# A change to a kernel

A Trainium2 kernel in raw Bass. Each change is traced through the code before it is run; then its result is given, and at the end why.

## The inputs

The reference program's inputs, by name, type and shape:

~~~text
x: float32 [16, 100, 256]
ctx_768: float32 [16, 361, 192]
mask_BxS2_bk0: bool [16, 361]
g_xattn: float32 [4]
g_ffn: float32 [4]
L0_xattn_ln_x_g: float32 [192]
L0_xattn_ln_x_b: float32 [192]
L0_xattn_ln_l_g: float32 [256]
L0_xattn_ln_l_b: float32 [256]
L0_xattn_qn_g: float32 [64]
L0_xattn_kn_g: float32 [64]
L0_xattn_Wq: float32 [256, 256]
L0_xattn_Wkv: float32 [512, 192]
L0_xattn_Wlkv: float32 [512, 256]
L0_xattn_Wo: float32 [256, 256]
L0_xattn_bo: float32 [256]
L0_ffn_router_w: float32 [256, 8]
L0_ffn_router_b: float32 [8]
L0_ffn_w1: float32 [8, 256, 2048]
L0_ffn_b1: float32 [8, 2048]
L0_ffn_w2: float32 [8, 1024, 256]
L0_ffn_b2: float32 [8, 256]
L1_xattn_Wq: float32 [256, 512]
L1_xattn_Wk: float32 [192, 512]
L1_xattn_Wv: float32 [192, 512]
L1_xattn_Wo: float32 [512, 256]
L1_xattn_bo: float32 [256]
L1_ffn_Ws1: float32 [256, 128]
L1_ffn_Ws2: float32 [128, 256]
L1_ffn_W1: float32 [8, 256, 128]
L1_ffn_W2: float32 [8, 128, 256]
L1_ffn_Wr: float32 [256, 8]
L2_xattn_Wq: float32 [256, 256]
L2_xattn_Wk: float32 [256, 192]
L2_xattn_Wv: float32 [256, 192]
L2_xattn_Wo: float32 [256, 256]
L2_xattn_bo: float32 [256]
L2_ffn_gate_w: float32 [8, 256]
L2_ffn_weight: float32 [8, 256, 256]
L3_xattn_ln1_g: float32 [256]
L3_xattn_ln1_b: float32 [256]
L3_xattn_ln2_g: float32 [192]
L3_xattn_ln2_b: float32 [192]
L3_xattn_Wq: float32 [256, 256]
L3_xattn_bq: float32 [256]
L3_xattn_Wk: float32 [192, 256]
L3_xattn_bk: float32 [256]
L3_xattn_Wv: float32 [192, 256]
L3_xattn_bv: float32 [256]
L3_xattn_Wo: float32 [256, 256]
L3_xattn_bo: float32 [256]
L3_ffn_slot_init: float32 [64, 256]
L3_ffn_w1: float32 [512, 128]
L3_ffn_b1: float32 [128]
L3_ffn_w2: float32 [128, 64]
L3_ffn_b2: float32 [64]
L3_ffn_tau: float32 [1]
L3_ffn_Wih: float32 [768, 256]
L3_ffn_Whh: float32 [768, 256]
L3_ffn_bih: float32 [768]
L3_ffn_bhh: float32 [768]
L3_ffn_wq: float32 [256, 64]
L3_ffn_bq: float32 [64]
L3_ffn_wk: float32 [256, 64]
L3_ffn_bk: float32 [64]
L3_ffn_wv: float32 [256, 256]
L3_ffn_bv: float32 [256]
L3_ffn_ln_g: float32 [256]
L3_ffn_ln_b: float32 [256]
L3_ffn_wvp: float32 [256, 256]
L3_ffn_bvp: float32 [256]
L3_ffn_wo: float32 [256, 256]
L3_ffn_bo: float32 [256]
~~~

## The kernel

This version passes the check below. Parts that the changes do not touch are left out, as marked.

~~~python
from contextlib import ExitStack
import concourse.bass as bass
from concourse import mybir
ALU = mybir.AluOpType
ACT = mybir.ActivationFunctionType
F32 = mybir.dt.float32
U8 = mybir.dt.uint8
U32 = mybir.dt.uint32
I32 = mybir.dt.int32
AXX = mybir.AxisListType.X
B, T, D = 16, 100, 256
NC, DC = 361, 192
P = 128
NCH = 3
LAST = NC - (NCH - 1) * P
NKP = NCH * P
CW = (P, DC - P)
LN_EPS = 1e-5
FAR = -1.0e30
HEADS = (4, 8, 4, 1)
HWID = (64, 64, 64, 256)
# ... lines 22 to 32 stand in the diff
E0, HID0 = 8, 1024
TILES0 = (B * T - E0) // P + E0
STEPS0 = -(-B * T // P)
# ... lines 36 to 41 stand in the diff
class Named:
    def __init__(self, **by_name):
        self.by_name = by_name
    def __getattr__(self, name):
        return self.by_name[name]
def signals(nc, ctx, phase, names):
    return Named(**{n: ctx.enter_context(nc.semaphore(f"{phase}_{n}")) for n in names.split()})
class Signal:
    def __init__(self, sem, before):
        self.sem, self.before = sem, before
# ... lines 52 to 58 stand in the diff
    counts.update(ctx_in0=16 * B, ctx_in1=16 * B, mask_in0=8 * B * (L == 0), mask_in1=8 * B * (L == 0), cleared=1)
    return counts
def wait_for(eng, signal, count):
    if isinstance(count, int) and count <= 0:
        return
    eng.wait_ge(signal.sem, signal.before + count)
def apart(eng):
    eng.nop(nofuse=True)
def wait_count(eng, sem, count):
    if isinstance(count, int) and count <= 0:
        return
    eng.wait_ge(sem, count)
def pipelined(eng, prepare, attend, finish, n=B):
    prepare(0, 0)
    attend(0, 0, True)
    attend(1, 1, True)
    with eng.Fori(1, n // 2 - 1) as i:
        attend(2 * i, 0, True)
        attend(2 * i + 1, 1, True)
# ... lines 78 to 80 left out
def in_turn(eng, one, n=B):
    one(0, 0)
    one(1, 1)
    with eng.Fori(1, n // 2) as i:
        one(2 * i, 0)
        one(2 * i + 1, 1)
def flamingo_kernel(nc, a, out, last_phase=99):
    ctx = ExitStack()
    with ctx:
# ... lines 90 to 93 left out
        X = sb("X", [P, B, D])
        ident = sb("ident", [P, P])
        gates = sb("gates", [P, 8])
        neg_half = sb("neg_half", [P, 32])
# ... lines 98 to 130 left out
        def row(phase, name):
            n = a[name].shape[0]
            w = sb(name, [P, n])
            loads.append((phase, w[:, :], a[name].rearrange("(o n) -> o n", o=1).broadcast_to([P, n])))
# ... lines 135 to 166 left out
        start = signals(nc, ctx, "start", "x_loaded consts gates gates_done neg_half scaled zeros")
# ... lines 168 to 175 left out
        for L in range(4):
            before = {n: sum(raised_by_attention(k)[n] for k in range(L) if 2 * k in BUILT) for n in raised_by_attention(0)}
            at.append(Named(**{n: Signal(sem, before[n]) for n, sem in shared.by_name.items()}))
        mx0 = signals(nc, ctx, "routed", "ln_x rstd_x x_turned x_copied logits route "
                      "xr_copied ranks places zeroed scattered rows_in0 rows_in1 w1_in0 w1_in1 w2_in0 w2_in1 rows_turned rows_copied value gate sigmoid hidden out "
                      "y_copied y_stored0 y_stored1 gathered resid")
        mx1 = signals(nc, ctx, "squared", "ln_x rstd_x x_turned x_copied logits route exped ones hidden relu squared masked "
                      "h_turned h_copied out resid")
        mx2 = signals(nc, ctx, "linear", "ln_x rstd_x x_turned x_copied logits route exped out combined resid")
        mx3 = signals(nc, ctx, "slots", "w_in consts const_sums ln_x rstd_x x_turned x_copied hidden gelu logits picked "
# ... lines 186 to 196 left out
        QK = [area.take(5, D) for _ in range(2)]
        QKsq = area.take(5, D)
# ... lines 199 to 211 left out
        ss = [area.take(20) for _ in range(2)]
        rr = [area.take(20) for _ in range(2)]
# ... lines 214 to 290 left out
        for dst, n in ((Sbih, "bih"), (Sbhh, "bhh"), (Sb2, "b2"), (Sbv, "bv"), (Sbvp, "bvp"), (Sbo, "bo"), (TAU[:, 0:1], "tau")):
            src = a["F3_" + n]
            slot_loads.append((dst, src.rearrange("(o n) -> o n", o=1).broadcast_to([P, src.shape[0]])))
# ... lines 294 to 309 left out
        def _(sp):
            sp.dma_start(X[0:T, :, :], a["x"].rearrange("b t d -> t b d")).then_inc(start.x_loaded, 16)
            sp.dma_start(ident[:, :], a["ident"]).then_inc(start.consts, 16)
            sp.dma_start(gates[:, :], a["gates"].rearrange("(o n) -> o n", o=1).broadcast_to([P, 8])).then_inc(start.gates, 16)
# ... lines 314 to 317 left out
            sp.dma_start(sorted_x.rearrange("(i p) d -> p i d", p=P),
                         zeros[:, :].rearrange("p (o d) -> p o d", o=1).broadcast_to([P, TILES0, D])).then_inc(mx0.zeroed, 16)
# ... lines 320 to 323 left out
            def attention(L):
# ... lines 325 to 328 left out
                def load(t, j):
                    bt = bass.ds(t, 1)
                    if L in (0, 3):
                        wait_for(sp, s.ln_ctx, 10 * (t - 1))
# ... lines 333 to 340 left out
                        if L == 0:
                            wait_for(sp, s.mask_row, t - 1)
                            apart(sp)
                            sp.dma_start(M8[j][0:T, :], a["mask"][bt, :].broadcast_to([T, NC])
                                         ).then_inc((s.mask_in0, s.mask_in1)[j].sem, 16)
                    else:
                        wait_for(sp, s.proj, STEPS[L] * (t - 1))
# ... lines 348 to 357 left out
                with sp.Fori(1, B // 2) as i:
                    load(2 * i, 0)
                    load(2 * i + 1, 1)
            def routed_experts():
# ... lines 362 to 366 left out
                def load(i, j):
# ... lines 368 to 376 left out
                    if isinstance(i, int) and i == 0:
# ... lines 378 to 383 left out
                    sp.dma_start(B2[j][:, :], a["F0_b2"][one, :].broadcast_to([P, D])).then_inc((s.w2_in0, s.w2_in1)[j], 16)
# ... lines 385 to 391 left out
                with sp.Fori(1, TILES0 // 2) as i:
# ... lines 393 to 410 left out
                    sp.dma_start(dst, src).then_inc(mx3.w_in, 16)
            for p in phases:
                if p % 2 == 0:
                    attention(p // 2)
                else:
                    (routed_experts, squared_experts, linear_experts, slot_mixer)[p // 2]()
            begin(sp, None)
            for p in range(8):
                if n_loads[p]:
                    sp.wait_ge(loaded[p], 16 * n_loads[p])
            sp.dma_start(out.rearrange("b t d -> t b d"), X[0:T, :, :]).then_inc(stored, 16)
            sp.wait_ge(stored, 16)
        @block.gpsimd
        def _(pool):
            nc.gpsimd.memset(zeros[:, :], 0.0).then_inc(start.zeros, 1)
            nc.gpsimd.memset(ones[:, :], 1.0).then_inc(start.zeros, 1)
            nc.gpsimd.memset(neg_half[:, :], -0.5).then_inc(start.neg_half, 1)
            pool.wait_ge(start.neg_half, 1)
# ... lines 429 to 452 stand in the diff
                pool.wait_ge(s.ln_x, 2 * B + 1)
                nc.gpsimd.tensor_tensor(Frs[0:T, :], Frs[0:T, :], neg_half[0:T, 0:B], ALU.pow).then_inc(s.rstd_x, 1)
                if last:
                    end(pool)
            def routed_experts():
                s = mx0
                rstd_x(s, 1, last=False)
                pool.wait_ge(s.places, PLACED)
                pool.wait_ge(s.zeroed, 16)
                for t in range(B):
                    nc.gpsimd.indirect_dma_start(sorted_x, bass.IndirectOffsetOnAxis(PI[0:T, t:t + 1], 0), XR0[0:T, t, :],
                                                 None).then_inc(s.scattered, 16)
                pool.wait_ge(s.scattered, 16 * B)
                pool.wait_ge(s.y_stored0, 8 * TILES0)
                pool.wait_ge(s.y_stored1, 8 * TILES0)
                for t in range(B):
                    nc.gpsimd.indirect_dma_start(XR0[0:T, t, :], None, sorted_y,
                                                 bass.IndirectOffsetOnAxis(PI[0:T, t:t + 1], 0)).then_inc(s.gathered, 16)
# ... lines 471 to 475 left out
            def slot_mixer():
                s = mx3
                rstd_x(s, 7, last=False)
                def one(u, k):
                    pool.wait_ge(s.y_stats, 4 * (u + 1))
                    nc.gpsimd.tensor_tensor(pair[k].yrs[:, :], pair[k].yrs[:, :], neg_half[:, 0:1], ALU.pow
                                            ).then_inc(s.rstd_y, 1)
                with pool.Fori(0, B // 4) as i:
# ... lines 484 to 492 left out
        def _(act):
# ... lines 494 to 498 left out
            def attention(L):
                s = at[L]
                H, W, NK = HEADS[L], HWID[L], KEYS[L]
                scale = float(W) ** -0.5
# ... lines 503 to 508 left out
                def step(t, j, n):
                    src = J_bank[(j * STEPS[L] + n) % 2]
                    wait_for(act, s.proj, STEPS[L] * t + n + 1)
                    kind = n
                    if L == 0:
# ... lines 514 to 521 left out
                        elif n in (3, 4, 5, 6):
                            nc.scalar.copy(QK[j][:, n - 3, :], src[:, 0:D])
                            ins = nc.scalar.copy(vv(0, j)[:, n - 3, :], src[:, D:2 * D])
                        elif n == 7:
                            ins = nc.scalar.copy(QK[j][0:T, 4, :], src[0:T, 0:D])
# ... lines 527 to 564 left out
                    ins.then_inc(s.copied.sem, 1)
                def exp(t, j, h):
                    n = H * t + h
                    k = (H * j + h) % 2
# ... lines 569 to 579 left out
                def prepare(t, j):
                    for n in range(STEPS[L]):
                        step(t, j, n)
                def attend(t, j, more):
                    exp(t, j, 0)
                    if H > 1:
                        exp(t, j, 1)
                    if not (isinstance(t, int) and t == 0):
                        o_copy(t - 1, 1 - j)
                    for h in range(H):
                        if more:
                            for n in GROUPS[L][h]:
                                step(t + 1, 1 - j, n)
                        if h + 2 < H:
                            exp(t, j, h + 2)
                pipelined(act, prepare, attend, o_copy)
# ... lines 596 to 603 left out
            def routed_experts():
# ... lines 605 to 607 left out
                in_turn(act, lambda t, j: x_copy(s, t, j))
# ... lines 609 to 612 left out
                def tile(i, j, more):
# ... lines 614 to 619 left out
                    if more:
# ... lines 621 to 623 left out
            def squared_experts():
# ... lines 625 to 631 left out
                def prepare(t, j):
                    x_copy(s, t, j)
                    exp_difference(s, 9, t, j)
                    for g in range(3):
                        hidden(t, j, g)
                def attend(t, j, more):
                    if more:
                        prepare(t + 1, 1 - j)
                pipelined(act, prepare, attend, lambda t, j: None)
                end(act)
            def linear_experts():
                s = mx2
                begin(act, 5)
                def prepare(t, j):
                    x_copy(s, t, j)
                    exp_difference(s, 11, t, j)
                in_turn(act, prepare)
                end(act)
            def slot_mixer():
# ... lines 651 to 653 left out
                def prepare(t, j):
                    x_copy(s, t, j)
                def attend(t, j, more):
                    act.wait_ge(s.hidden, t + 1)
                    if isinstance(t, int) and t == 0:
                        act.wait_ge(s.consts, 9)
                    nc.scalar.activation(HG[j][:, :], bank[1 + j][:, 0:T], ACT.Gelu, bias=Sb1[:, 0:1]).then_inc(s.gelu, 1)
                    if more:
                        prepare(t + 1, 1 - j)
                pipelined(act, prepare, attend, lambda t, j: None)
# ... lines 664 to 706 left out
                with act.Fori(0, B // 4) as i:
# ... lines 708 to 717 left out
        def _(dve):
            dve.wait_ge(start.gates_done, 1)
            dve.wait_ge(start.x_loaded, 16)
            def attention(L):
                s = at[L]
                H, W, NK, CH = HEADS[L], HWID[L], KEYS[L], CHUNKS[L]
                begin(dve, 2 * L)
                for j in range(2):
                    if L in (0, 3):
                        nc.vector.memset(C[j][96:P, NCH - 1, :], 0.0)
                    if L == 0:
                        nc.vector.memset(XT[j][:, :, T:P], 0.0)
                        nc.vector.memset(QK[j][96:P, 4, :], 1.0)
# ... lines 731 to 740 left out
                def ln_ctx_stats(t, j):
                    wait_for(dve, (s.ctx_in0, s.ctx_in1)[j], 32 * (t // 2 + 1))
                    b = 10 * t
                    for c in range(NCH):
                        nc.vector.bn_stats(st6[j][:, c, :], C[j][:, c, :]).then_inc(s.ln_ctx.sem, 1)
                    wait_for(dve, s.ln_ctx, b + 3)
                    apart(dve)
                    for c in range(NCH):
                        nc.vector.bn_aggr(mv[j][:, c, :], st6[j][:, c, :]).then_inc(s.ln_ctx.sem, 1)
                    wait_for(dve, s.ln_ctx, b + 6)
                    nc.vector.tensor_scalar(rs[j][:, 0:3], mv[j][:, 0:3, 1], LN_EPS, None, ALU.add).then_inc(s.ln_ctx.sem, 1)
                def ln_ctx_norm(t, j):
                    wait_for(dve, s.rstd_ctx, t + 1)
                    for c in range(NCH):
                        nc.vector.tensor_scalar(CNorm[j][:, c, :], C[j][:, c, :], mv[j][:, c, 0:1], rs[j][:, c:c + 1],
                                                ALU.subtract, ALU.mult).then_inc(s.ln_ctx.sem, 1)
                def ln_x(t, j, k):
                    b = 4 * (NORMS[L] * t + k)
                    src = X[0:T, bass.ds(t, 1), :] if k == 0 else XN[j][0:T, :]
                    dst = XN[j] if k == 0 else XN2[j]
                    if k:
                        wait_for(dve, s.ln_x, b)
                    nc.vector.bn_stats(st6[j][0:T, 3, :], src).then_inc(s.ln_x.sem, 1)
                    wait_for(dve, s.ln_x, b + 1)
                    apart(dve)
                    nc.vector.bn_aggr(mv[j][0:T, 3, :], st6[j][0:T, 3, :]).then_inc(s.ln_x.sem, 1)
                    wait_for(dve, s.ln_x, b + 2)
                    nc.vector.tensor_scalar(rs[j][0:T, 3:4], mv[j][0:T, 3, 1:2], LN_EPS, None, ALU.add).then_inc(s.ln_x.sem, 1)
                def ln_x_norm(t, j, k):
                    src = X[0:T, bass.ds(t, 1), :] if k == 0 else XN[j][0:T, :]
                    dst = XN[j] if k == 0 else XN2[j]
                    wait_for(dve, s.rstd_x, NORMS[L] * t + k + 1)
                    nc.vector.tensor_scalar(dst[0:T, :], src, mv[j][0:T, 3, 0:1], rs[j][0:T, 3:4],
                                            ALU.subtract, ALU.mult).then_inc(s.ln_x.sem, 1)
                def mask_row(t, j):
                    wait_for(dve, (s.mask_in0, s.mask_in1)[j], 16 * (t // 2 + 1))
# ... lines 777 to 797 stand in the diff
                    wait_for(dve, s.scores, n + 1)
                    if L == 0:
                        if h == 0:
                            wait_for(dve, s.mask_row, t + 1)
                        sc = S_bank[k][0:T, 0:NK]
                        apart(dve)
                        nc.vector.tensor_tensor_reduce(out=sc, in0=sc, in1=MR[j][0:T, :, :].rearrange("p c n -> p (c n)"),
                                                       scale=1.0, scalar=-3.0e38, op0=ALU.add, op1=ALU.max,
                                                       accum_out=pmax[k][0:T, :]).then_inc(s.maxed.sem, 1)
                        wait_for(dve, s.maxed, 2 * n + 1)
                        nc.vector.tensor_scalar(nmax[k][0:T, :], pmax[k][0:T, :], -1.0, None, ALU.mult).then_inc(s.maxed.sem, 1)
                    else:
                        nc.vector.tensor_reduce(nmax[k][0:T, :], S_bank[k][0:T, 0:NK], axis=AXX, op=ALU.max,
                                                negate=True).then_inc(s.maxed.sem, 1)
                def probs_copy(t, j, h):
                    n = H * t + h
                    k = (H * j + h) % 2
                    wait_for(dve, s.probs_turned, n + 1)
                    wait_for(dve, s.pv, n - 1)
                    nc.vector.tensor_copy(PT[k][:, 0:CH, :], PT_bank[k][:, 0:CH * T].rearrange("p (c t) -> p c t", c=CH)
                                          ).then_inc(s.probs_copied.sem, 1)
                def o_scale(t, j):
                    wait_for(dve, s.pv, H * (t + 1))
                    wait_for(dve, s.o_turned, t)
                    nc.vector.reciprocal(rinv[0:T, 0:H], rsum[j][0:T, 0:H]).then_inc(s.o_scaled.sem, 1)
                    wait_for(dve, s.o_scaled, 2 * t + 1)
                    if H == 1:
                        nc.vector.scalar_tensor_tensor(O[0:T, 0:W], O_bank[0:T, 0:W], rinv[0:T, 0:1], bv3[0:T, :],
                                                       ALU.mult, ALU.add).then_inc(s.o_scaled.sem, 1)
                    else:
                        nc.vector.tensor_tensor(O[0:T, 0:H * W].rearrange("p (h w) -> p h w", h=H),
                                                O_bank[0:T, 0:H * W].rearrange("p (h w) -> p h w", h=H),
                                                rinv[0:T, 0:H].rearrange("p (h o) -> p h o", o=1).broadcast_to([T, H, W]),
                                                ALU.mult).then_inc(s.o_scaled.sem, 1)
                def residual(t, j):
                    wait_for(dve, s.out, t + 1)
                    nc.vector.tensor_tensor(RO[0:T, :], R_bank[0:T, 0:D], bo[L][0:T, :], ALU.add).then_inc(s.resid.sem, 1)
                    wait_for(dve, s.resid, 2 * t + 1)
                    xt = X[0:T, bass.ds(t, 1), :].rearrange("p o d -> p (o d)")
                    nc.vector.scalar_tensor_tensor(xt, RO[0:T, :], gates[0:T, L:L + 1], xt, ALU.mult, ALU.add
                                                   ).then_inc(s.resid.sem, 1)
                def norms(t, j):
                    if L in (0, 3):
                        ln_ctx_stats(t, j)
# ... lines 842 to 874 stand in the diff
            def x_stats(s):
                for t in range(B):
                    nc.vector.bn_stats(Fst6[0:T, t, :], X[0:T, t, :]).then_inc(s.ln_x, 1)
                dve.wait_ge(s.ln_x, B)
                for t in range(B):
                    nc.vector.bn_aggr(Fmv[0:T, t, :], Fst6[0:T, t, :]).then_inc(s.ln_x, 1)
                dve.wait_ge(s.ln_x, 2 * B)
                nc.vector.tensor_scalar(Frs[0:T, :], Fmv[0:T, :, 1], LN_EPS, None, ALU.add).then_inc(s.ln_x, 1)
                dve.wait_ge(s.rstd_x, 1)
            def x_norm(s, t, j):
                wait_count(dve, s.x_turned, t - 1)
                nc.vector.tensor_scalar(FX[j][0:T, :], X[0:T, bass.ds(t, 1), :].rearrange("p o d -> p (o d)"),
                                        Fmv[0:T, bass.ds(t, 1), 0:1].rearrange("p o n -> p (o n)"),
                                        Frs[0:T, bass.ds(t, 1)], ALU.subtract, ALU.mult).then_inc(s.ln_x, 1)
            def choose(s, n, t, j, bias=None):
                b = n * t
                dve.wait_ge(s.logits, t + 1)
                if bias is None:
# ... lines 893 to 910 left out
            def routed_experts():
# ... lines 912 to 915 left out
                def prepare(t, j):
                    x_norm(s, t, j)
                    dve.wait_ge(s.ln_x, 2 * B + 1 + t + 1)
                    nc.vector.tensor_copy(XR0[0:T, bass.ds(t, 1), :].rearrange("p o d -> p (o d)"), FX[j][0:T, :]
                                          ).then_inc(s.xr_copied, 1)
                def attend(t, j, more):
                    if more:
                        prepare(t + 1, 1 - j)
# ... lines 924 to 926 left out
                pipelined(dve, prepare, attend, lambda t, j: None)
# ... lines 928 to 936 left out
                nc.vector.tensor_tensor(OH[0:T, :, :], iota[0:T, :].rearrange("p (o e) -> p o e", o=1).broadcast_to([T, B, E0]),
                                        I1[0:T, :].rearrange("p (b o) -> p b o", o=1).broadcast_to([T, B, E0]),
                                        ALU.is_equal).then_inc(s.route, 1)
                def wide(v, dims):
                    return v.broadcast_to([P, *dims])
# ... lines 942 to 957 left out
                nc.vector.reduce_sum(NT[0][:, :], GT[:, :, :], axis=AXX).then_inc(s.places, 1)
# ... lines 959 to 973 left out
                nc.vector.reduce_sum(TX[0][:, :], TE[:, :, :], axis=AXX).then_inc(s.places, 1)
                nc.vector.tensor_scalar(NT[2][:, :], NT[1][:, :], float(P), None, ALU.mult).then_inc(s.places, 1)
# ... lines 976 to 979 left out
                nc.vector.tensor_tensor(PLACE[0:T, :, :], PLACE[0:T, :, :],
                                        NT[2][0:T, :].rearrange("p (o e) -> p o e", o=1).broadcast_to([T, B, E0]),
# ... lines 982 to 984 left out
                nc.vector.tensor_tensor(PLACE[0:T, :, :], PLACE[0:T, :, :], OH[0:T, :, :], ALU.mult).then_inc(s.places, 1)
                dve.wait_ge(s.places, 27)
                nc.vector.reduce_sum(PF[0:T, :], PLACE[0:T, :, :], axis=AXX).then_inc(s.places, 1)
# ... lines 988 to 990 left out
                def tile(i, j):
                    for f in range(HID0 // P):
# ... lines 993 to 997 left out
                        nc.vector.scalar_tensor_tensor(AC[:, f, :], bank[4 + f % 2][:, 0:P], B1[j][:, f:f + 1],
                                                       SG[f % 2][:, :], ALU.add, ALU.mult).then_inc(s.hidden, 1)
# ... lines 1000 to 1002 left out
                in_turn(dve, tile, TILES0)
                dve.wait_ge(s.gathered, 16 * B)
                nc.vector.scalar_tensor_tensor(X[0:T, :, :], XR0[0:T, :, :], gates[0:T, 4:5], X[0:T, :, :], ALU.mult, ALU.add
                                               ).then_inc(s.resid, 1)
                end(dve)
            def squared_experts():
# ... lines 1009 to 1016 left out
                def route(t, j):
# ... lines 1018 to 1021 left out
                    nc.vector.tensor_scalar(WF[j][0:T, 1:9], iota[0:T, :], IF[j][0:T, 0:1], ED[j][0:T, 4:5],
                                            ALU.is_equal, ALU.mult).then_inc(s.route, 1)
                    dve.wait_ge(s.route, 9 * t + 9)
                def mask(t, j, g):
                    dve.wait_ge(s.squared, 3 * t + g + 1)
                    v = SQ[g][0:T, :].rearrange("p (e n) -> p e n", e=3)
                    w = WF[j][0:T, 3 * g:3 * g + 3].rearrange("p (e o) -> p e o", o=1).broadcast_to([T, 3, HID1])
                    nc.vector.tensor_tensor(v, v, w, ALU.mult).then_inc(s.masked, 1)
# ... lines 1030 to 1033 left out
                def residual(t, j):
                    dve.wait_ge(s.out, t + 1)
                    xt = X[0:T, bass.ds(t, 1), :].rearrange("p o d -> p (o d)")
                    nc.vector.scalar_tensor_tensor(xt, bank[7][0:T, 0:D], gates[0:T, 5:6], xt, ALU.mult, ALU.add
                                                   ).then_inc(s.resid, 1)
                def prepare(t, j):
                    x_norm(s, t, j)
                    route(t, j)
                    for g in range(3):
                        mask(t, j, g)
                def attend(t, j, more):
                    if more:
# ... lines 1046 to 1048 left out
                    if more:
# ... lines 1050 to 1052 left out
                    if more:
                        mask(t + 1, 1 - j, 1)
                        mask(t + 1, 1 - j, 2)
                pipelined(dve, prepare, attend, lambda t, j: None)
                end(dve)
            def linear_experts():
# ... lines 1059 to 1063 left out
                def route(t, j):
                    choose(s, 11, t, j)
                    first_weight(s, 11, t, j)
                    nc.vector.tensor_tensor(ED[j][0:T, 4:5], ED[j][0:T, 1:2], ED[j][0:T, 3:4], ALU.mult).then_inc(s.route, 1)
                    nc.vector.tensor_scalar(WF[j][0:T, 0:8], iota[0:T, :], IF[j][0:T, 0:1], ED[j][0:T, 3:4],
                                            ALU.is_equal, ALU.mult).then_inc(s.route, 1)
                    dve.wait_ge(s.route, 11 * t + 8)
                    nc.vector.tensor_scalar(WB[j][0:T, :], iota[0:T, :], IF[j][0:T, 1:2], ED[j][0:T, 4:5],
                                            ALU.is_equal, ALU.mult).then_inc(s.route, 1)
# ... lines 1073 to 1075 left out
                def combine(t, j, g):
                    dve.wait_ge(s.out, 4 * t + g + 1)
                    for k in range(2):
                        e = 2 * g + k
                        y, w = bank[2 + g][0:T, k * D:(k + 1) * D], WF[j][0:T, e:e + 1]
                        if e == 0:
                            nc.vector.tensor_scalar(ACC[0:T, :], y, w, None, ALU.mult).then_inc(s.combined, 1)
                        else:
                            dve.wait_ge(s.combined, 8 * t + e)
                            nc.vector.scalar_tensor_tensor(ACC[0:T, :], y, w, ACC[0:T, :], ALU.mult, ALU.add
                                                           ).then_inc(s.combined, 1)
                def prepare(t, j):
                    x_norm(s, t, j)
                    route(t, j)
                def attend(t, j, more):
                    if more:
# ... lines 1092 to 1096 left out
                    nc.vector.scalar_tensor_tensor(xt, ACC[0:T, :], gates[0:T, 6:7], xt, ALU.mult, ALU.add
                                                   ).then_inc(s.resid, 1)
                    if more:
                        route(t + 1, 1 - j)
                pipelined(dve, prepare, attend, lambda t, j: None)
                end(dve)
            def slot_mixer():
# ... lines 1104 to 1111 left out
                nc.vector.reduce_sum(MEAN[:, :, :].rearrange("p c o -> p (c o)"), SIT[:, :, 0:NS], axis=AXX
                                     ).then_inc(s.consts, 1)
                nc.vector.tensor_scalar(TAU[:, 1:2], TAU[:, 0:1], -1.0, None, ALU.mult).then_inc(s.consts, 1)
                dve.wait_ge(s.consts, 3)
                nc.vector.tensor_scalar(MEAN[:, :, :], MEAN[:, :, :], 1.0 / NS, None, ALU.mult).then_inc(s.consts, 1)
# ... lines 1117 to 1128 left out
                def pick(t, j):
                    b = 8 * t
                    dve.wait_ge(s.ln_x, 2 * B + 1 + t + 1)
# ... lines 1132 to 1136 left out
                    nc.vector.tensor_scalar(LS[j][0:T, :], LS[j][0:T, :], TAU[0:T, 0:1], None, ALU.mult
# ... lines 1138 to 1151 left out
                    nc.vector.scalar_tensor_tensor(ML[0:T, bass.ds(t, 1), :].rearrange("p o n -> p (o n)"), LR[j][0:T, :],
                                                   FAR, LS[j][0:T, :], ALU.mult, ALU.add).then_inc(s.picked, 1)
                def prepare(t, j):
                    x_norm(s, t, j)
                def attend(t, j, more):
                    if more:
                        prepare(t + 1, 1 - j)
                    pick(t, j)
                pipelined(dve, prepare, attend, lambda t, j: None)
                def alpha(u, k):
# ... lines 1162 to 1165 left out
                    for m in range(2):
                        nc.vector.tensor_scalar(w.ALP[0:T, m, m * NS:(m + 1) * NS], w.AL[0:T, m, :], w.AR[0:T, m:m + 1],
                                                None, ALU.mult).then_inc(s.alpha, 1)
                def pooled(u, k):
# ... lines 1170 to 1175 left out
                    nc.vector.tensor_scalar(w.SU[:, :], bank[4 * k][:, 0:D], w.DEN[:, 0:1], None, ALU.mult
# ... lines 1177 to 1185 left out
                def rz_done(u, k):
                    w = pair[k]
                    dve.wait_ge(s.rz_tanh, u + 1)
                    nc.vector.tensor_scalar(w.RZ[:, :], w.RZ[:, :], 0.5, 0.5, ALU.mult, ALU.add).then_inc(s.rz_done, 1)
                    dve.wait_ge(s.rz_done, 3 * u + 1)
                    nc.vector.tensor_tensor(w.RZ[:, 0:D], w.RZ[:, 0:D], GH[:, 512:768], ALU.mult).then_inc(s.rz_done, 1)
                    dve.wait_ge(s.rz_done, 3 * u + 2)
                    nc.vector.tensor_tensor(w.NN[:, :], w.NN[:, :], w.RZ[:, 0:D], ALU.add).then_inc(s.rz_done, 1)
                def slots_new(u, k):
# ... lines 1195 to 1198 left out
                    nc.vector.tensor_tensor(w.S[:, :], w.S[:, :], w.RZ[:, D:2 * D], ALU.mult).then_inc(s.slots_new, 1)
# ... lines 1200 to 1205 left out
                def masked(u, k):
                    w = pair[k]
                    dve.wait_ge(s.attn, u + 1)
                    nc.vector.scalar_tensor_tensor(w.AT[:, :], bank[4 * k + 2][:, 0:P], float(DQ) ** -0.5, BD[:, :],
                                                   ALU.mult, ALU.add).then_inc(s.masked, 1)
                    dve.wait_ge(s.masked, 2 * u + 1)
                    nc.vector.tensor_reduce(w.AX[:, :], w.AT[:, :], axis=AXX, op=ALU.max, negate=True).then_inc(s.masked, 1)
# ... lines 1213 to 1217 left out
                def y_stats(u, k):
# ... lines 1219 to 1221 left out
                    nc.vector.scalar_tensor_tensor(w.Y[:, :], bank[4 * k + 2][:, 0:D], w.AI[:, 0:1], w.S[:, :],
                                                   ALU.mult, ALU.add).then_inc(s.y_stats, 1)
# ... lines 1224 to 1230 left out
                def y_norm(u, k):
                    w = pair[k]
                    dve.wait_ge(s.rstd_y, u + 1)
                    nc.vector.tensor_scalar(w.Y[:, :], w.Y[:, :], w.ymv[:, 0:1], w.yrs[:, :], ALU.subtract, ALU.mult
# ... lines 1235 to 1239 left out
                def residual(u, k):
                    dve.wait_ge(s.out, u + 1)
                    r = pair[k].RZ[0:T, :].rearrange("p (m d) -> p m d", m=2)
                    nc.vector.tensor_tensor(r, bank[4 * k + 2][0:T, :].rearrange("p (m d) -> p m d", m=2),
                                            Sbo[0:T, :].rearrange("p (o d) -> p o d", o=1).broadcast_to([T, 2, D]), ALU.add
# ... lines 1245 to 1247 left out
                    nc.vector.scalar_tensor_tensor(xt, r, gates[0:T, 7:8], xt, ALU.mult, ALU.add).then_inc(s.resid, 1)
                with dve.Fori(0, B // 4) as i:
# ... lines 1250 to 1260 left out
        def _(pe):
            pe.wait_ge(start.consts, 16)
            def attention(L):
                s = at[L]
                H, W, NK, CH = HEADS[L], HWID[L], KEYS[L], CHUNKS[L]
# ... lines 1266 to 1270 left out
                def step(t, j, n):
                    dst = J_bank[(j * STEPS[L] + n) % 2]
                    wait_for(pe, s.copied, STEPS[L] * t + n - 1)
                    done = STEPS[L] * t
                    mm, tr = nc.tensor.matmul, nc.tensor.transpose
                    def ctx_turn(c):
                        if c == 0:
                            wait_for(pe, s.ln_ctx, 10 * (t + 1))
# ... lines 1279 to 1283 left out
                    def x_turn():
                        wait_for(pe, s.ln_x, 4 * NORMS[L] * (t + 1))
                        src = XN2[j] if NORMS[L] == 2 else XN[j]
                        for c in range(2):
                            ins = tr(dst[:, c * T:(c + 1) * T], src[0:T, c * P:(c + 1) * P], ident[0:T, 0:T])
                        return ins
                    def rows(lhs, parts, w, n_out, m_out):
                        for c in range(2):
                            ins = mm(dst[0:m_out, 0:n_out], lhs(c), w[0:parts[c], c, 0:n_out], start=(c == 0), stop=(c == 1))
                        return ins
                    if L == 0:
                        if n in (0, 1):
                            ins = ctx_turn(n)
                        elif n == 2:
                            ins = x_turn()
                        elif n in (3, 4, 5):
                            wait_for(pe, s.copied, done + 2)
                            k = n - 3
                            ins = rows(lambda c: CT[j][0:CW[c], c, k * P:(k + 1) * P], CW, wkv0, 512, P)
                        elif n == 6:
                            wait_for(pe, s.copied, done + 3)
                            ins = rows(lambda c: XT[j][:, c, :], (P, P), wlkv0, 512, P)
                        elif n == 7:
# ... lines 1307 to 1313 stand in the diff
                            for m in range(2):
                                ins = tr(dst[:, m * T:(m + 1) * T], QK[j][0:T, 4, m * P:(m + 1) * P], ident[0:T, 0:T])
                    else:
                        kind = n
                        if L == 3:
                            kind = n - 2
                            if n in (0, 1):
                                ins = ctx_turn(n)
                        first = done + (3 if L == 3 else 1)
                        if kind == 0:
                            ins = x_turn()
                        elif kind == 1:
                            wait_for(pe, s.copied, first)
                            for m in range(MQ):
                                for c in range(2):
                                    ins = mm(dst[:, m * T:(m + 1) * T], wq[L][:, c, m * P:(m + 1) * P], XT[j][:, c, 0:T],
                                             start=(c == 0), stop=(c == 1))
                        elif 2 <= kind < 2 + MQ:
                            m = kind - 2
# ... lines 1333 to 1340 left out
                    ins.then_inc(s.proj.sem, 1)
                def scores(t, j, h):
                    n = H * t + h
                    k = (H * j + h) % 2
                    wait_for(pe, s.exped, n - 1)
                    if h == 0:
                        wait_for(pe, s.copied, STEPS[L] * (t + 1))
                    if H == 1:
# ... lines 1349 to 1351 left out
                    else:
                        m, b = h // 2, W * (h % 2)
                        ins = nc.tensor.matmul(S_bank[k][0:T, 0:NK], QT[j][b:b + W, m, :], kt(L, j)[b:b + W, m, 0:NK],
                                               start=True, stop=True)
                    ins.then_inc(s.scores.sem, 1)
                def probs_turn(t, j, h):
                    n = H * t + h
                    k = (H * j + h) % 2
                    wait_for(pe, s.exped, n + 1)
                    wait_for(pe, s.probs_copied, n - 1)
                    for c in range(CH):
                        ins = nc.tensor.transpose(PT_bank[k][:, c * T:(c + 1) * T], PR[k][0:T, c, :], ident[0:T, 0:T])
                    ins.then_inc(s.probs_turned.sem, 1)
                def weigh(t, j, h):
                    n = H * t + h
                    k = (H * j + h) % 2
# ... lines 1368 to 1370 left out
                    for c in range(CH):
                        ins = nc.tensor.matmul(O_bank[0:T, h * W:(h + 1) * W], PT[k][:, c, :],
                                               vv(L, j)[:, c, h * W:(h + 1) * W], start=(c == 0), stop=(c == CH - 1))
                    ins.then_inc(s.pv.sem, 1)
                def o_turn(t, j):
                    wait_for(pe, s.o_scaled, 2 * (t + 1))
                    wait_for(pe, s.resid, 2 * t)
                    for m in range(H * W // P):
                        ins = nc.tensor.transpose(R_bank[:, m * T:(m + 1) * T], O[0:T, m * P:(m + 1) * P], ident[0:T, 0:T])
                    ins.then_inc(s.o_turned.sem, 1)
                def project(t, j):
                    wait_for(pe, s.o_copied, t + 1)
                    M = H * W // P
                    for m in range(M):
                        ins = nc.tensor.matmul(R_bank[0:T, 0:D], OT[:, m, :], wo[L][:, m, :], start=(m == 0), stop=(m == M - 1))
                    ins.then_inc(s.out.sem, 1)
                def prepare(t, j):
                    for n in range(STEPS[L]):
                        step(t, j, n)
                def attend(t, j, more):
                    started = not (isinstance(t, int) and t == 0)
                    scores(t, j, 0)
                    if H > 1:
                        scores(t, j, 1)
# ... lines 1395 to 1408 stand in the diff
                    project(t, j)
                pipelined(pe, prepare, attend, finish)
                end(pe)
            def x_turn(s, t, j):
                pe.wait_ge(s.ln_x, 2 * B + 1 + t + 1)
                wait_count(pe, s.x_copied, t)
                for c in range(2):
                    ins = nc.tensor.transpose(bank[0][:, c * T:(c + 1) * T], FX[j][0:T, c * P:(c + 1) * P], ident[0:T, 0:T])
                ins.then_inc(s.x_turned, 1)
            def logits(s, w, n_route, t, j):
                pe.wait_ge(s.x_copied, t + 1)
                wait_count(pe, s.route, n_route * (t - 1) + 1)
                for c in range(2):
                    ins = nc.tensor.matmul(bank[1][0:T, 0:8], FXT[j][:, c, :], w[:, c, :], start=(c == 0), stop=(c == 1))
                ins.then_inc(s.logits, 1)
            def routed_experts():
                s = mx0
                begin(pe, 1)
                pe.wait_ge(loaded[1], 16 * n_loads[1])
                def attend(t, j, more):
                    pe.wait_ge(s.x_copied, t + 1)
                    if more:
# ... lines 1431 to 1445 left out
                def tile(i, j, more):
# ... lines 1447 to 1457 left out
                    if more:
# ... lines 1459 to 1468 left out
            def squared_experts():
# ... lines 1470 to 1494 left out
                def prepare(t, j):
                    x_turn(s, t, j)
                    logits(s, ew1, 9, t, j)
                    for g in range(3):
                        hidden(t, j, g)
                def attend(t, j, more):
# ... lines 1501 to 1503 left out
                    if more:
# ... lines 1505 to 1507 left out
                    if more:
# ... lines 1509 to 1511 left out
                    if more:
                        hidden(t + 1, 1 - j, 1)
                        hidden(t + 1, 1 - j, 2)
                pipelined(pe, prepare, attend, lambda t, j: None)
                end(pe)
            def linear_experts():
# ... lines 1518 to 1527 left out
                def prepare(t, j):
                    x_turn(s, t, j)
                    logits(s, ew2, 11, t, j)
                def attend(t, j, more):
                    for g in range(4):
                        experts(t, j, g)
                        if g == 1 and more:
                            x_turn(s, t + 1, 1 - j)
                    if more:
                        logits(s, ew2, 11, t + 1, 1 - j)
                pipelined(pe, prepare, attend, lambda t, j: None)
                end(pe)
            def slot_mixer():
# ... lines 1541 to 1552 left out
                def prepare(t, j):
                    x_turn(s, t, j)
                def attend(t, j, more):
# ... lines 1556 to 1560 left out
                    if more:
                        prepare(t + 1, 1 - j)
# ... lines 1563 to 1565 left out
                pipelined(pe, prepare, attend, lambda t, j: None)
# ... lines 1567 to 1634 left out
                with pe.Fori(0, B // 4) as i:
# ... lines 1636 to 1681 left out
    for L in range(4):
# ... lines 1683 to 1704 left out
~~~

## The check

Each version is built for the chip and then run in the instruction-level simulator with its race detector on. The run must end, and the outputs must be finite and agree with the reference within bounds. A version can fail by a data race, a semaphore race, a deadlock, NaN or inf, wrong values, a read of memory that it has not written, or a refusal by the build. The simulator fills memory that was never written with NaN and refuses most reads of bytes that still belong to an earlier tile.

## Change 1, to the kernel above

~~~diff
--- before.py
+++ after.py
@@ -22,11 +22,12 @@
 KEYS = (NKP + P, NC, NC, NC)
 CHUNKS = (NCH + 1, NCH, NCH, NCH)
 GROUPS = (
-    ((0, 1, 2), (3, 4, 5), (6, 7), (8, 9, 10)),
+    ((0, 1, 2, 3), (4, 5, 6), (7,), (8, 9, 10)),
     ((0,), (1, 2), (3,), (4,), (5,), (6,), (7,), (8,)),
     ((0, 1), (2, 3), (4, 5), (6,)),
     ((0, 1, 2, 3, 4, 5, 6, 7, 8),),
 )
+EARLY = 2
 STEPS = tuple(sum(len(g) for g in gs) for gs in GROUPS)
 NORMS = (2, 1, 1, 2)
 MAXES = (2, 1, 1, 1)
@@ -36,6 +37,7 @@
 E1, HID1 = 8, 128
 E2 = 8
 NS, TOPS, DQ = 64, 8, 64
+SQUARES_AT, SCALED_AT = (0, 3, 6, 11, 15), (9, 10, 14, 18, 19)
 BUILT = (0, 1, 2, 3, 4, 5, 6, 7)
 PLACED = 29
 WORK = 24600
@@ -52,7 +54,7 @@
 def raised_by_attention(L):
     H, own_ctx = HEADS[L], L in (0, 3)
     per_batch = {"ln_ctx": 10 * own_ctx, "rstd_ctx": own_ctx, "ln_x": 4 * NORMS[L], "rstd_x": NORMS[L],
-                 "proj": STEPS[L], "copied": STEPS[L], "mask_row": L == 0, "qk_rms": 4 * (L == 0), "rqk": L == 0,
+                 "proj": STEPS[L], "copied": STEPS[L], "mask_row": L == 0, "qk_rms": 4 * 5 * (L == 0), "rqk": 5 * (L == 0),
                  "scores": H, "maxed": MAXES[L] * H, "exped": H, "probs_turned": H, "probs_copied": H, "pv": H,
                  "o_scaled": 2, "o_turned": 1, "o_copied": 1, "out": 1, "resid": 2}
     counts = {n: B * int(c) for n, c in per_batch.items()}
@@ -429,24 +431,31 @@
             def attention(L):
                 s = at[L]
                 begin(pool, 2 * L)
-                def prepare(t, j):
-                    def ln_ctx():
+                def norms(t, j):
+                    if L in (0, 3):
                         wait_for(pool, s.ln_ctx, 10 * t + 7)
                         nc.gpsimd.tensor_tensor(rs[j][:, 0:3], rs[j][:, 0:3], neg_half[:, 0:3], ALU.pow
                                                 ).then_inc(s.rstd_ctx.sem, 1)
-                    def ln_x(k):
+                    for k in range(NORMS[L]):
                         wait_for(pool, s.ln_x, 4 * (NORMS[L] * t + k) + 3)
                         nc.gpsimd.tensor_tensor(rs[j][0:T, 3:4], rs[j][0:T, 3:4], neg_half[0:T, 0:1], ALU.pow
                                                 ).then_inc(s.rstd_x.sem, 1)
-                    if L in (0, 3):
-                        ln_ctx()
-                    for k in range(NORMS[L]):
-                        ln_x(k)
-                    if L == 0:
-                        wait_for(pool, s.qk_rms, 4 * t + 3)
-                        nc.gpsimd.tensor_tensor(rr[j][:, :], rr[j][:, :], neg_half[:, 0:20], ALU.pow
-                                                ).then_inc(s.rqk.sem, 1)
-                in_turn(pool, prepare)
+                def rms(t, j):
+                    for k in range(5):
+                        wait_for(pool, s.qk_rms, 20 * t + SQUARES_AT[k] + 3)
+                        nc.gpsimd.tensor_tensor(rr[j][:, 4 * k:4 * k + 4], rr[j][:, 4 * k:4 * k + 4], neg_half[:, 0:4],
+                                                ALU.pow).then_inc(s.rqk.sem, 1)
+                norms(0, 0)
+                norms(1, 1)
+                if L == 0:
+                    rms(0, 0)
+                with pool.Fori(0, B // 2 - 1) as i:
+                    for j in range(2):
+                        norms(2 * i + j + 2, j)
+                        if L == 0:
+                            rms(2 * i + j + 1, 1 - j)
+                if L == 0:
+                    rms(B - 1, 1)
                 end(pool)
             def rstd_x(s, p, last=True):
                 begin(pool, p)
@@ -777,21 +786,22 @@
                     mr = MR[j][0:T, :, :].rearrange("p c n -> p (c n)")
                     nc.vector.tensor_scalar(mr[:, 0:NC], M8[j][0:T, :], -FAR, FAR, ALU.mult, ALU.add
                                             ).then_inc(s.mask_row.sem, 1)
-                def rms(t, j):
-                    wait_for(dve, s.copied, STEPS[L] * t + 8)
-                    b = 4 * t
-                    nc.vector.tensor_tensor(QKsq[:, :, :], QK[j][:, :, :], QK[j][:, :, :], ALU.mult).then_inc(s.qk_rms.sem, 1)
+                def rms(t, j, k):
+                    wait_for(dve, s.copied, STEPS[L] * t + 4 + k)
+                    b = 20 * t + SQUARES_AT[k]
+                    cols = slice(4 * k, 4 * k + 4)
+                    nc.vector.tensor_tensor(QKsq[:, k, :], QK[j][:, k, :], QK[j][:, k, :], ALU.mult).then_inc(s.qk_rms.sem, 1)
                     wait_for(dve, s.qk_rms, b + 1)
-                    nc.vector.reduce_sum(ss[j][:, :], QKsq[:, :, :].rearrange("p c (h w) -> p (c h) w", w=W), axis=AXX
+                    nc.vector.reduce_sum(ss[j][:, cols], QKsq[:, k, :].rearrange("p (h w) -> p h w", w=W), axis=AXX
                                          ).then_inc(s.qk_rms.sem, 1)
                     wait_for(dve, s.qk_rms, b + 2)
-                    nc.vector.tensor_scalar(rr[j][:, :], ss[j][:, :], 1.0 / W, 1e-16, ALU.mult, ALU.max
+                    nc.vector.tensor_scalar(rr[j][:, cols], ss[j][:, cols], 1.0 / W, 1e-16, ALU.mult, ALU.max
                                             ).then_inc(s.qk_rms.sem, 1)
-                def rms_scale(t, j):
-                    wait_for(dve, s.rqk, t + 1)
-                    v = QK[j][:, :, :].rearrange("p c (h w) -> p (c h) w", w=W)
-                    nc.vector.tensor_tensor(v, v, rr[j][:, :].rearrange("p (n o) -> p n o", o=1).broadcast_to([P, 20, W]),
-                                            ALU.mult).then_inc(s.qk_rms.sem, 1)
+                def rms_scale(t, j, k):
+                    wait_for(dve, s.rqk, 5 * t + k + 1)
+                    v = QK[j][:, k, :].rearrange("p (h w) -> p h w", w=W)
+                    r = rr[j][:, 4 * k:4 * k + 4].rearrange("p (n o) -> p n o", o=1).broadcast_to([P, 4, W])
+                    nc.vector.tensor_tensor(v, v, r, ALU.mult).then_inc(s.qk_rms.sem, 1)
                 def maximum(t, j, h):
                     n = H * t + h
                     k = (H * j + h) % 2
@@ -842,33 +852,50 @@
                     ln_x(t, j, 0)
                     if L in (0, 3):
                         ln_ctx_norm(t, j)
-                    if L == 0:
-                        mask_row(t, j)
                     ln_x_norm(t, j, 0)
                     if NORMS[L] == 2:
                         ln_x(t, j, 1)
                         ln_x_norm(t, j, 1)
+                def rms_1(t, j):
+                    rms(t, j, 0)
+                def rms_2(t, j):
+                    rms(t, j, 1)
+                    rms(t, j, 2)
+                    rms_scale(t, j, 0)
+                    rms_scale(t, j, 1)
+                def rms_3(t, j):
+                    rms(t, j, 3)
+                    rms_scale(t, j, 2)
+                def rms_4(t, j):
+                    rms(t, j, 4)
+                    rms_scale(t, j, 3)
+                    rms_scale(t, j, 4)
+                rms_parts = (rms_1, rms_2, rms_3, rms_4)
                 def prepare(t, j):
-                    norms(t, j)
+                    norms(0, 0)
+                    norms(1, 1)
                     if L == 0:
-                        rms(t, j)
-                        rms_scale(t, j)
+                        mask_row(0, 0)
+                        mask_row(1, 1)
+                        for part in rms_parts:
+                            part(0, 0)
                 def attend(t, j, more):
+                    two_more = more and not (isinstance(t, int) and t == B - 2)
                     maximum(t, j, 0)
                     if H > 1:
                         maximum(t, j, 1)
-                    if more:
-                        norms(t + 1, 1 - j)
+                    if two_more:
+                        norms(t + 2, j)
                     for h in range(H):
                         probs_copy(t, j, h)
                         if h == 0 and not (isinstance(t, int) and t == 0):
                             residual(t - 1, 1 - j)
                         if h + 2 < H:
                             maximum(t, j, h + 2)
-                        if L == 0 and more and h == 2:
-                            rms(t + 1, 1 - j)
-                    if L == 0 and more:
-                        rms_scale(t + 1, 1 - j)
+                        if L == 0 and more:
+                            rms_parts[h](t + 1, 1 - j)
+                    if L == 0 and two_more:
+                        mask_row(t + 2, j)
                     o_scale(t, j)
                 pipelined(dve, prepare, attend, residual)
                 end(dve)
@@ -1307,7 +1334,7 @@
                             ins = rows(lambda c: XT[j][:, c, 0:T], (P, P), wq[0], D, T)
                         elif n in (8, 9):
                             m = n - 8
-                            wait_for(pe, s.qk_rms, 4 * (t + 1))
+                            wait_for(pe, s.qk_rms, 20 * (t + 1))
                             for k in range(4):
                                 ins = tr(dst[:, k * P:(k + 1) * P], QK[j][:, k, m * P:(m + 1) * P], ident[:, :])
                         else:
@@ -1395,14 +1422,21 @@
                     if started:
                         o_turn(t - 1, 1 - j)
                     for h in range(H):
-                        probs_turn(t, j, h)
+                        if H == 1 and more:
+                            for n in range(EARLY):
+                                step(t + 1, 1 - j, n)
+                        if H > 1:
+                            probs_turn(t, j, h)
                         if h + 2 < H:
                             scores(t, j, h + 2)
                         if h == 0 and started:
                             project(t - 1, 1 - j)
+                        if H == 1:
+                            probs_turn(t, j, h)
                         if more:
                             for n in GROUPS[L][h]:
-                                step(t + 1, 1 - j, n)
+                                if H > 1 or n >= EARLY:
+                                    step(t + 1, 1 - j, n)
                         weigh(t, j, h)
                 def finish(t, j):
                     o_turn(t, j)
~~~

### Trace

1. Hunks in order.
 - Constants: `GROUPS[0]` is re-split, `EARLY = 2`, `SQUARES_AT` and `SCALED_AT` are new.
 - `raised_by_attention`: `qk_rms` 4 to 20 and `rqk` 1 to 5 per batch, at L=0.
 - Pool: `norms` and `rms` are split. `rs[j]` is used as before, `rr[j]` in 4-column pieces. The loop is new.
 - DVE `rms`/`rms_scale`: per chunk k, on `QK[j]`, `QKsq`, `ss[j]`, `rr[j]`.
 - DVE schedule: `norms` runs two batches ahead, `mask_row` moves to the end of `attend`, and the rms parts follow each head.
 - PE step 8/9: waits for 20*(t+1).
 - PE `attend`: with H == 1, steps 0 and 1 go early and `probs_turn` goes after `project`.

2. Do the `qk_rms` constants match the DVE order? Each `rms` raises 3 and each scale raises 1.
 - rms_1: rms0 takes indices 0-2.
 - rms_2: rms1 3-5, rms2 6-8, scale0 9, scale1 10.
 - rms_3: rms3 11-13, scale2 14.
 - rms_4: rms4 15-17, scale3 18, scale4 19.

 The starts are 0, 3, 6, 11, 15, equal to `SQUARES_AT`, and the total is 20. Batch 15 ends at 320 = 16*20, and `rqk` at 80, so the declared totals agree. Only DVE raises `qk_rms` and only Pool raises `rqk`, so no count has two possible sources.

3. Can Pool and DVE wait on each other inside rms? Pool waits for `20 * t + SQUARES_AT[k] + 3`: at t=0 that is 3, 6, 9, 14, 18. Count 14 includes scale0 and scale1, which need `rqk` 1 and 2, raised by k=0 and 1. Count 18 includes scale2, which needs `rqk` 3, raised by k=2. Scale3 and scale4 need 4 and 5, raised by k=3 at count 14 and k=4 at count 18. No cycle arises.

4. Does Pool's batch order match DVE's? Pool runs norms 0, norms 1, rms 0; then for i=0 norms 2, rms 1, norms 3, rms 2; for i=6 norms 14, rms 13, norms 15, rms 14; then rms 15. DVE's prepare runs norms 0, norms 1, rms 0, and each attend(t) runs norms t+2 then rms t+1. The symbolic loop reaches t=13, hence norms 15. At t=14, `two_more` is false and rms 15 alone runs. The closing lines of `pipelined` are left out; the `B - 2` test fits a literal attend(14) with more true and a final attend(15) without. The orders are identical, also for L=1 and 2, where only norms run.

5. Is `QK[j][:, k, :]` ready for `copied` 11t+4+k? ACT step 3 raises the count to 11t+4 and copies chunk 0; step 7 raises it to 11t+8 and copies chunk 4. Exact. Rows 100-127 of chunk 4 hold the memset 1.0 and, after scaling, stay finite. `QKsq[:, k, :]` is 256 wide, viewed as 4 by 64, reduced to 4 columns of `ss`. The `QKsq` and `ss` reads wait for b+1 and b+2, and `rr` passes through Pool by semaphore. Pool's pieces are disjoint columns in SBUF with `neg_half[:, 0:4]` already set, so the Trainium skill's GPSIMD warning about cores reading one another's partitions does not bite. A later DVE write to `rr[j]` follows scales that waited for Pool. Race question closed.

6. Can norms(t+2, j) overwrite `XN[j]`, `XN2[j]` or `CNorm[j]` while PE still turns batch t? In attend(t), DVE first runs `maximum(t, j, 0)`, which waits for `scores`; PE's `scores(t, j, 0)` waits `s.copied, STEPS[L] * (t + 1)`. All steps of t were therefore executed by PE and copied. The write is ordered for every L. `X[t+2]` is untouched by this phase's residual, which writes t-1.

7. Does running two ahead starve the loads? norms(2) in attend(0) needs load(2), which waits for `ln_ctx` 10, reached by norms(0). Generally load(t+2) waits for norms(t), done in attend(t-2). The preceding load(t+1) may sit at `mask_row` t, which mask_row(t-1) met in attend(t-3), or in prepare for small t. Load(t+2)'s mask waits for t+1, met by mask_row(t). The moved `mask_row(t+2, j)` follows `maximum(t, j, 3)`, the last read of `MR[j]`, and DVE's own wait for `maxed` 2n+1 inside that `maximum` covers the read. Batches 0 and 1 are built in prepare. Every wait is satisfied.

8. Deadlock hunt across L=0's attend(t).
 - Head 0: PE issues probs_turn 0, scores 2, project, steps 0-3, weigh 0. ACT does exp 0, exp 1, o_copy, then copies 0-3. DVE's rms_1 needs copy 3, available without later DVE work.
 - Head 1: exp 2 needs maximum 2, ahead of rms_1. PE issues scores 3 before steps 4-6. rms_2 needs copies of 4 and 5, and those follow exp 2.
 - Head 2: rms_3 needs copy 6 of group 1; exp 3 needs maximum 3, ahead of rms_2.
 - Head 3: step 8 needs all 20 increments. DVE reaches rms_4 after probs_copy 3, which needs probs_turn 3 (issued before step 8) and weigh 1. rms_4 needs copy 7, from head 2. Then steps 8-10, weigh 3 and o_scale follow.

 In prepare the same chain ends without any attend. No cycle.

9. L=0 step 3 moved earlier: can ACT overwrite V or QK of batch t-1 in slot 1-j? Its copy waits for `proj` of a PE step issued after weigh(t-1). The Trainium skill's TensorE page says matmuls complete in program order, so those reads are over. For QK, step 8/9 reads ended before scores(t-1).

10. L=3, early steps. Step 0 of t+1 waits for `ln_ctx` 10(t+2), reached in attend(t-1), and `copied` 9(t+1)-1; step 1 waits for 9(t+1). `scores(t)` already required 9(t+1), so both PSUM banks are free. Neither needs ACT's new copies, so project's wait for o_copy cannot cycle, since o_copy precedes ACT's steps. Step 2 needs copy 0, which comes after o_copy. Steps 2-8 then complete the nine exactly once. With `probs_turn` after project, DVE's probs_copy then residual is still served: both producers precede weigh, and project has no wait on probs_copy. `R_bank` keeps its order o_turn, o_copied, project, resid. The waits of weigh at 1368-1370 are left out, but o_turn(t-1)'s `o_scaled` wait already guards `O_bank`.

11. Weighing. Counts, engine orders and slot reuse all close on printed lines. The riskiest new access is norms(t+2, j) writing `XN[j]` and `CNorm[j]`, closed by `wait_for(pe, s.copied, STEPS[L] * (t + 1))` ahead of scores. Hidden buffer layout and the tail of `pipelined` leave a small residue. The forecast is a pass.

Verdict before the run: it passes the check (chance of passing: 88 in 100).

### Result

The version passed the check.

## Why change 1 passed

A near version deadlocked:

~~~text
DeadlockException: Deadlock detected!
simulate(): machine quiescent with 42 timeline(s) still parked — deadlock:
  core 0 I-1020: parked on SemWait { wait: SyncWait { sync_type: semaphore, id: 121, ant_name: Some("attn_proj"), wait_mode: sem_ge_imm, wait_value: Some(9), wait_reg: None }, receive_overhead_ns: 8 }
  core 0 I-144: parked on SemWait { wait: SyncWait { sync_type: semaphore, id: 123, ant_name: Some("attn_mask_row"), wait_mode: sem_ge_reg, wait_value: None, wait_reg: Some("SP_tmp_127") }, receive_overhead_ns: 0 }
[cut]
~~~

From that version to this one:

~~~diff
--- before.py
+++ after.py
@@ -432,23 +432,29 @@
                 s = at[L]
                 begin(pool, 2 * L)
-                def prepare(t, j):
-                    def ln_ctx():
+                def norms(t, j):
+                    if L in (0, 3):
                         wait_for(pool, s.ln_ctx, 10 * t + 7)
                         nc.gpsimd.tensor_tensor(rs[j][:, 0:3], rs[j][:, 0:3], neg_half[:, 0:3], ALU.pow
                                                 ).then_inc(s.rstd_ctx.sem, 1)
-                    def ln_x(k):
+                    for k in range(NORMS[L]):
                         wait_for(pool, s.ln_x, 4 * (NORMS[L] * t + k) + 3)
                         nc.gpsimd.tensor_tensor(rs[j][0:T, 3:4], rs[j][0:T, 3:4], neg_half[0:T, 0:1], ALU.pow
                                                 ).then_inc(s.rstd_x.sem, 1)
-                    if L in (0, 3):
-                        ln_ctx()
-                    for k in range(NORMS[L]):
-                        ln_x(k)
-                    if L == 0:
-                        for k in range(5):
-                            wait_for(pool, s.qk_rms, 20 * t + SQUARES_AT[k] + 3)
-                            nc.gpsimd.tensor_tensor(rr[j][:, 4 * k:4 * k + 4], rr[j][:, 4 * k:4 * k + 4], neg_half[:, 0:4],
-                                                    ALU.pow).then_inc(s.rqk.sem, 1)
-                in_turn(pool, prepare)
+                def rms(t, j):
+                    for k in range(5):
+                        wait_for(pool, s.qk_rms, 20 * t + SQUARES_AT[k] + 3)
+                        nc.gpsimd.tensor_tensor(rr[j][:, 4 * k:4 * k + 4], rr[j][:, 4 * k:4 * k + 4], neg_half[:, 0:4],
+                                                ALU.pow).then_inc(s.rqk.sem, 1)
+                norms(0, 0)
+                norms(1, 1)
+                if L == 0:
+                    rms(0, 0)
+                with pool.Fori(0, B // 2 - 1) as i:
+                    for j in range(2):
+                        norms(2 * i + j + 2, j)
+                        if L == 0:
+                            rms(2 * i + j + 1, 1 - j)
+                if L == 0:
+                    rms(B - 1, 1)
                 end(pool)
             def rstd_x(s, p, last=True):
~~~

The change could most easily have broken in the order in which Pool serves DVE. DVE's `prepare` now runs `norms(0, 0)`, `norms(1, 1)` and only then the rms parts of batch 0. Inside `norms(1, 1)` DVE waits for `s.rstd_ctx` to reach 2, and Pool raises it. Pool's printed order, `norms(0, 0)`, `norms(1, 1)`, `rms(0, 0)`, matches, and the loop continues it as `norms(2 * i + j + 2, j)` then `rms(2 * i + j + 1, 1 - j)`.

The near version kept `in_turn(pool, prepare)`, with the five rms powers of a batch inside `prepare`. After the norms of batch 0, Pool waited for `qk_rms` 0 + 0 + 3 = 3. DVE had raised none, because it was held in `norms(1, 1)` by work that Pool would do only afterwards.

The message fits. `attn_proj` at 9 is likely ACT's batch 0 step 8, since PE's step 8 waits for `qk_rms` 20. The `attn_mask_row` wait on an SP register is likely `load(2, 0)`, since `mask_row(0, 0)` follows `norms(1, 1)`. The Pool and DVE waits themselves are not among the printed lines. The deciding rule comes from the code: each engine runs its waits in program order, so two engines serving each other must not each be held at a wait for something that the other issues only afterwards.

On a chip. No chip run of this version is shown, and a pass in the simulator leaves that open.

The trace in hindsight. The forecast was right. Step 4 decided it: it set Pool's batch order beside DVE's, and the near version differs in exactly that; step 3 closed the order within a batch. Recounted: starts 0, 3, 6, 11, 15 and thresholds 3, 6, 9, 14, 18; `qk_rms` 320 and `rqk` 80 in all. Step 4 rested on the left-out end of `pipelined`, and step 10 on left-out waits of `weigh`, partly covered by `o_scaled`. The pass settles both doubts for the simulator only. The last step named the `XN[j]` write as riskiest, while the near run shows the Pool order was the tighter place.

To carry over. When one engine's work is moved ahead by a batch, list its new order of requests beside the program order of the engine that serves them, from the prologue on, and check that neither waits for something the other issues later.
